# A change to a kernel

A Trainium2 kernel in raw Bass. Each change is traced through the code before it is run; then its result is given, and at the end why.

## The inputs

From the reference program:

~~~python
kernel_name = 'mk_flamingo_gated_d2_seqx_r4_d2bd43'
~~~

The reference program's inputs, by name, type and shape:

~~~text
x: float32 [128, 128, 256]
ctx_1024: float32 [128, 128, 256]
mask_BxSxS2_ik1: int32 [128, 128, 128]
g_xattn: float32 [2]
g_ffn: float32 [2]
L0_ffn_kernel: bfloat16 [256, 256]
L0_ffn_input_scale: float32 [1]
L0_ffn_kernel_scale: float32 [1]
L0_ffn_bias: bfloat16 [256]
L1_xattn_Wq: float32 [256, 256]
L1_xattn_bq: float32 [256]
L1_xattn_Wk: float32 [256, 256]
L1_xattn_bk: float32 [256]
L1_xattn_Wv: float32 [256, 256]
L1_xattn_bv: float32 [256]
L1_xattn_Wo: float32 [256, 256]
L1_xattn_bo: float32 [256]
L1_ffn_weight: float32 [256, 256]
L1_ffn_gamma: float32 [256]
L1_ffn_beta: float32 [256]
~~~

## The kernel

This version passes the check below. Parts that the changes do not touch are left out, as marked.

~~~python
from contextlib import ExitStack
import concourse.bass as bass
from concourse import mybir
FP32 = mybir.dt.float32
BF16 = mybir.dt.bfloat16
I32 = mybir.dt.int32
U32 = mybir.dt.uint32
ALU = mybir.AluOpType
ACT = mybir.ActivationFunctionType
AX = mybir.AxisListType
P = 128
D = 256
H = 16
DH = D // H
G = 4
HG = H // G
DC = D // P
VW = DH + 1
RING = 4
UNROLL = 2 * RING
EPS = 1e-5
SCALE = float(DH) ** -0.5
MASKED = -float(2 ** 100)
ROUND = 1.5 * 2.0 ** 23
# ... lines 25 to 29 left out
EXPONENT = 0x7F800000
QMAX = 127.0
THRESHOLD = 0.7
def build(nc, x, ctx, mask, g_xattn, g_ffn, f8_kernel, in_scale, kernel_scale, f8_bias,
          wq, bq, wk, bk, wv, bv, wo, bo, w_tern, gamma, beta, out):
    NB = x.shape[0]
# ... lines 36 to 39 left out
    def rows(v):
        return v.rearrange("(a n) -> a n", a=1).partition_broadcast(P)
    stack = ExitStack()
    with stack:
        def sb(name, shape, dt):
            return stack.enter_context(nc.sbuf_tensor(name, shape, dt))
        def ps(name, shape, dt):
            return stack.enter_context(nc.psum_tensor(name, shape, dt))
        def sem(name):
            return stack.enter_context(nc.semaphore(name))
        X = sb("X", [P, NB * D], FP32)
        identf = sb("identf", [P, P], FP32)
        ident = sb("ident", [P, P], BF16)
# ... lines 53 to 57 left out
        bqk_T = sb("bqk_T", [P, 4], FP32)
# ... lines 59 to 63 left out
        wqT, wkT, wvT, woT = wT
# ... lines 65 to 70 left out
        U = [sb(f"U{n}", [P, 4, P], FP32)[:, :, :] for n in range(RING)]
        UM = [sb(f"UM{n}", [P, 4, 2, P], FP32)[:, :, :, :] for n in range(RING)]
        a_probs = [sb(f"probs{n}", [P, H // 2, P], FP32)[:, :, :] for n in range(2)]
        spare = sb("spare", [P, 4 * D], FP32)
        a_t, a_e = spare[:, 0:2 * D], spare[:, 2 * D:4 * D]
        in_T = [spare[:, n * 2 * D:(n + 1) * 2 * D].rearrange("p (c t) -> p c t", c=4) for n in range(2)]
        a_ctx = [sb(f"ctx{n}", [P, D], FP32)[:, :] for n in range(RING)]
        a_xn = [sb(f"xn{n}", [P, D], FP32)[:, :] for n in range(2)]
        V = [sb(f"V{n}", [P, H, VW], FP32) for n in range(RING)]
        sh = sb("sh", [P, 4 * P], BF16)[:, :]
        ones_b = sb("ones_b", [P, P], BF16)[:, :]
        sh_T = [sb(f"sh_T{n}", [P, 4 * P], BF16)[:, :] for n in range(2)]
        attn_T = sb("attn_T", [P, G, P], FP32)
        st6 = sb("st6", [P, 6], FP32)
        st6f = sb("st6f", [P, 6], FP32)
        st6_b = [sb(f"st6_b{n}", [P, 12], FP32) for n in range(2)]
        nmax = sb("nmax", [P, H], FP32)
        rden = sb("rden", [P, H], FP32)
# ... lines 89 to 95 left out
        cn_nT = ff_xy[:, :, :].rearrange("p c n -> p (c n)").bitcast(FP32).rearrange("p (c t) -> p c t", c=DC)
        mask_i = [ff_qq[:, n, :].bitcast(I32) for n in range(2)]
        mask_b = [ff_qT2[:, n, :] for n in range(RING)]
# ... lines 99 to 110 left out
        max_pair = ps("bank_max", [P, 2, HG, P], FP32)
        exp_pair = ps("bank_exp", [P, 2, HG, P], FP32)
        bank_max = [max_pair[:, n, :, :] for n in range(2)]
        bank_exp = [exp_pair[:, n, :, :] for n in range(2)]
        bank_t = [ps(f"bank_t{n}", [P, 512], FP32) for n in range(2)]
        bank_o = ps("bank_o", [P, 512], FP32)
        bank_m = ps("bank_m", [P, 512], FP32)
        bank_tb = [b[:, :].bitcast(BF16) for b in bank_t]
# ... lines 119 to 125 left out
        CONSTS = 19
# ... lines 127 to 141 left out
        mask_in = [sem(f"mask_in{n}") for n in range(2)]
# ... lines 143 to 146 left out
        max_read = sem("max_read")
        shift_made = sem("shift_made")
        shift_Td = sem("shift_Td")
        shift_out = sem("shift_out")
        scores = sem("scores")
        probs_made = sem("probs_made")
        attn_made = sem("attn_made")
        attn_out = sem("attn_out")
        attn_back = sem("attn_back")
        attn_read = sem("attn_read")
# ... lines 157 to 174 left out
        mask_used = sem("mask_used")
        in_Td = sem("in_Td")
        in_out = sem("in_out")
        bv_made = sem("bv_made")
        bv_out = sem("bv_out")
        pair_read = sem("pair_read")
        n1_made = sem("n1_made")
# ... lines 182 to 186 left out
        qk_proj = sem("qk_proj")
        u_made = sem("u_made")
        v_proj = sem("v_proj")
        v_out = sem("v_out")
        cn_T = sem("cn_T")
        cn_out = sem("cn_out")
        y_made = sem("y_made")
        y_read = sem("y_read")
# ... lines 195 to 202 left out
        def steps(run, lo, hi, first, last, engine, close=lambda: None):
            def outside(i):
                run(i, i % UNROLL, lambda off: 0 <= i + off < NB)
                close()
            for i in range(lo, first):
                outside(i)
            with engine.Fori(first, last - UNROLL + 1, UNROLL) as i:
                for k in range(UNROLL):
                    run(i + k, (first + k) % UNROLL, lambda off: True)
                close()
            for i in range(last, hi):
                outside(i)
        A_LO, A_HI, A_FIRST, A_LAST = -7, NB + 9, 12, 12 + (NB - 20) // UNROLL * UNROLL
        B_LO, B_HI, B_FIRST, B_LAST = -5, NB + 8, 9, 9 + (NB - 16) // UNROLL * UNROLL
        def xs(b):
            if isinstance(b, int):
                return X[:, b * D:(b + 1) * D]
            return X[:, bass.ds(b * D, D)]
        def xs2(b):
            if isinstance(b, int):
                return X[:, b * D:(b + 2) * D]
            return X[:, bass.ds(b * D, 2 * D)]
        def at(t, b):
            return t[:, b, :] if isinstance(b, int) else t[:, bass.ds(b, 1), :].rearrange("p o n -> p (o n)")
        x_view = X[:, :].rearrange("p (b n) -> p b n", n=D)
        def cols2(t, b):
            return t[:, b:b + 2] if isinstance(b, int) else t[:, bass.ds(b, 2)]
        def at2(t, b):
            return t[:, b:b + 2, :] if isinstance(b, int) else t[:, bass.ds(b, 2), :]
        def xs_pair(b):
            if isinstance(b, int):
                return X[:, b * D:(b + 2) * D]
            return X[:, bass.ds(b * D, 2 * D)]
        def steps_c(run, lo, hi, first, last, engine, close=lambda: None):
            def outside(i):
                run(i, i % RING, lambda off: 0 <= i + off < NB // 2)
                close()
            for i in range(lo, first):
                outside(i)
            with engine.Fori(first, last - RING + 1, RING) as i:
                for k in range(RING):
                    run(i + k, (first + k) % RING, lambda off: True)
                close()
            for i in range(last, hi):
                outside(i)
        C_FIRST, C_LAST = 4, 4 + (NB // 2 - 8) // RING * RING
        def col(t, b, w=1):
            return t[:, b:b + 1] if isinstance(b, int) else t[:, bass.ds(b, 1)]
# ... lines 251 to 267 left out
            def step_a(i, k, live):
                if live(3):
                    if live(-1):
                        sp.wait_ge(slot_used, 1)
                        sp.sem_inc(slot_used, -1)
                    s = (k + 3) % RING
                    sp.dma_start(a_ctx[s], at(ctx_d, i + 3)).then_inc(ctx_in[s], 16)
                if live(7):
                    sp.dma_start(xs(i + 7), at(x_d, i + 7)).then_inc(x_in[(k + 7) % UNROLL], 16)
# ... lines 277 to 286 left out
            def step_b(i, k, live):
                if live(4):
                    s = k % RING
                    if live(0):
                        sp.wait_ge(ctx_done, 1)
                        sp.sem_inc(ctx_done, -1)
                    sp.dma_start(a_ctx[s], at(ctx_d, i + 4)).then_inc(ctx_in[s], 16)
                if live(3):
                    if live(1):
                        sp.wait_ge(mask_used, 1)
                        sp.sem_inc(mask_used, -1)
                    s = (k + 1) % 2
                    sp.dma_start(mask_i[s], at(mask_d, i + 3)).then_inc(mask_in[s], 16)
# ... lines 300 to 302 left out
            def step_c(i, k):
                sp.wait_ge(x_done, 1)
                sp.sem_inc(x_done, -1)
                sp.dma_start(at2(out_d, 2 * i), at2(x_view, 2 * i)).then_inc(stored[k], 16)
# ... lines 307 to 314 left out
            def mine(ins):
                own[0] += 1
                ins.then_inc(pool_own, 1)
            def settle():
                pool.wait_ge(pool_own, own[0])
            def hand_back():
                if not own[0]:
                    return
                pool.wait_ge(pool_own, own[0])
                pool.sem_inc(pool_own, -own[0])
                own[0] = 0
# ... lines 326 to 386 left out
            def step_b(i, k, live):
                odd = k % 2 == 1
                s = k // 2 % 2
                if odd and (live(3) or live(-7)):
                    pool.wait_ge(stats_made, 1)
                    pool.sem_inc(stats_made, -1)
                    mine(nc.gpsimd.tensor_tensor(a_var[:, :], a_stat[:, s, :, 1],
                                                 eps_col[:, 0:1].broadcast_to([P, 4]), ALU.add))
                    mine(nc.gpsimd.tensor_tensor(a_shift[:, s, :], zero_col[:, 0:1].broadcast_to([P, 4]),
                                                 a_stat[:, s, :, 0], ALU.subtract))
                    settle()
                    if live(7) or live(-3):
                        pool.sem_inc(pair_read, 1)
                    mine(nc.gpsimd.tensor_tensor(a_rstd[:, s, :], a_var[:, :],
                                                 eps_col[:, 1:2].broadcast_to([P, 4]), ALU.pow))
                    settle()
                    if live(-7):
                        mine(nc.gpsimd.tensor_tensor(cols2(rstd4, i - 7), a_rstd[:, s, 0:2],
                                                     zero_col[:, 0:1].broadcast_to([P, 2]), ALU.add))
                        f_ins = nc.gpsimd.tensor_tensor(cols2(shift4, i - 7), a_shift[:, s, 0:2], a_rstd[:, s, 0:2],
                                                        ALU.mult)
                        f_ins.then_inc(n2_ready, 1)
                    if live(3):
                        nc.gpsimd.tensor_tensor(a_shift[:, s, 2:4], a_shift[:, s, 2:4], a_rstd[:, s, 2:4], ALU.mult)\
                          .then_inc(n1_made, 1)
                if live(0):
                    mine(nc.gpsimd.tensor_tensor(xs(i), xs(i), bo_bc[:, :], ALU.add))
                if live(-7):
                    pool.wait_ge(n2_made, 1)
                    pool.sem_inc(n2_made, -1)
                    mine(nc.gpsimd.tensor_tensor(n2[k % 2], n2[k % 2], gamma_bc[:, :], ALU.mult))
                    settle()
                    nc.gpsimd.tensor_tensor(n2[k % 2], n2[k % 2], beta_bc[:, :], ALU.add).then_inc(n2_scaled, 1)
                if live(1):
                    s = (k + 1) % RING
                    pool.wait_ge(u_made, 1)
                    pool.sem_inc(u_made, -1)
                    if live(0):
                        settle()
                    mine(nc.gpsimd.tensor_scalar(UM[s][:, :, 0, :], U[s][:, :, :], heads_eo[:, 0:1], 0.0,
                                                 ALU.mult, ALU.add))
                    nc.gpsimd.tensor_scalar(UM[s][:, :, 1, :], U[s][:, :, :], heads_eo[:, 1:2], 0.0,
                                            ALU.mult, ALU.add).then_inc(m_made, 1)
# ... lines 430 to 436 left out
        def _(act):
# ... lines 438 to 446 left out
            def copy_attn():
                act.wait_ge(attn_made, 1)
                act.sem_inc(attn_made, -1)
                nc.scalar.activation(attn_T[:, :, :].rearrange("p g t -> p (g t)"), bank_o[:, :], ACT.Copy)\
                  .then_inc(attn_out, 1)
            def exp_pair_of(n):
                act.wait_ge(scores, 1)
                act.sem_inc(scores, -1)
                nc.scalar.activation(a_probs[n], exp_pair[:, :, :, :].rearrange("p i h t -> p (i h) t"), ACT.Exp,
                                     scale=SCALE).then_inc(probs_made, 1)
            def normed(dst, b, s, n):
                return nc.scalar.activation(dst, xs(b), ACT.Identity, bias=a_shift[:, s, n:n + 1],
                                            scale=a_rstd[:, s, n:n + 1])
            def step_a(i, k, live):
# ... lines 461 to 463 left out
                if live(1):
                    act.wait_ge(in_Td, 1)
                    act.sem_inc(in_Td, -1)
                    nc.scalar.activation(U[(k + 1) % RING][:, :, :].rearrange("p c t -> p (c t)"), bank_t[0][:, :], ACT.Copy)\
                      .then_inc(in_out, 1)
                if live(-1):
                    act.wait_ge(shift_Td, 1)
                    act.sem_inc(shift_Td, -1)
                    nc.scalar.activation(sh_T[(k + 1) % 2], bank_tb[1][:, 0:4 * P], ACT.Copy).then_inc(shift_out, 1)
                if odd and live(-7):
                    if live(-11):
# ... lines 475 to 478 left out
                    nc.scalar.activation(a_y[(k - 7) // 2 % 2].rearrange("p b n -> p (b n)"), bank_m[:, :], ACT.Copy,
                                         scale=scales[:, 3:4]).then_inc(y_out, 1)
                if odd and (live(3) or live(-5)):
                    act.wait_ge(norm_made, 1)
# ... lines 483 to 491 left out
                if not odd and live(-6):
# ... lines 493 to 495 left out
                    nc.scalar.activation(ff_qT2[:, :, :].rearrange("p c t -> p (c t)"), bank_tb[1][:, 4 * P:8 * P],
                                         ACT.Copy, scale=F8_UP).then_inc(fq_out, 1)
                if live(-2):
                    copy_attn()
            steps(step_a, A_LO, A_HI, A_FIRST, A_LAST, act)
            act.drain().then_inc(pass_ends[0], 1)
            act.wait_ge(pass_ends[0], 5)
            def step_b(i, k, live):
                odd = k % 2 == 1
                if live(-2):
                    exp_pair_of(1)
                if live(-1):
                    act.wait_ge(shift_Td, 1)
                    act.sem_inc(shift_Td, -1)
                    nc.scalar.activation(sh_T[(k + 1) % 2], bank_tb[1][:, 0:4 * P], ACT.Copy).then_inc(shift_out, 1)
                if not odd and live(2):
                    act.wait_ge(n1_made, 1)
                    act.sem_inc(n1_made, -1)
                    for n in range(2):
                        normed(a_xn[n], i + 2 + n, (k // 2 + 1) % 2, 2 + n).then_inc(xn_made, 1)
                if live(-7):
                    if odd:
                        act.wait_ge(n2_ready, 1)
                        act.sem_inc(n2_ready, -1)
                    if live(-9):
                        act.wait_ge(n2_used, 1)
                        act.sem_inc(n2_used, -1)
                    nc.scalar.activation(n2[k % 2], xs(i - 7), ACT.Identity, bias=col(shift4, i - 7),
                                         scale=col(rstd4, i - 7)).then_inc(n2_made, 1)
                if live(1):
                    act.wait_ge(v_proj, 1)
                    act.sem_inc(v_proj, -1)
                    nc.scalar.activation(V[(k + 1) % RING][:, :, 0:DH],
                                         bank_m[:, 0:D].rearrange("p (h d) -> p h d", d=DH), ACT.Copy)\
                      .then_inc(v_out, 1)
                if live(-2):
                    exp_pair_of(0)
                if live(-3):
                    act.wait_ge(cn_T, 1)
                    act.sem_inc(cn_T, -1)
                    nc.scalar.activation(cn_nT.rearrange("p c t -> p (c t)"), bank_t[1][:, D:2 * D], ACT.Copy)\
                      .then_inc(cn_out, 1)
                if live(-2):
                    copy_attn()
                if live(2):
                    act.wait_ge(in_Td, 1)
                    act.sem_inc(in_Td, -1)
                    if live(6):
                        act.sem_inc(ctx_done, 1)
                    nc.scalar.activation(in_T[k % 2].rearrange("p c t -> p (c t)"), bank_t[0][:, :], ACT.Copy)\
                      .then_inc(in_out, 1)
            steps(step_b, B_LO, B_HI, B_FIRST, B_LAST, act)
            act.drain().then_inc(pass_ends[1], 1)
            act.wait_ge(pass_ends[1], 5)
            def step_c(i, k, live):
# ... lines 551 to 564 left out
        def _(vec):
            own = [0]
            def mine(ins):
                own[0] += 1
                ins.then_inc(vec_own, 1)
                return own[0]
            def settle(n=None):
                vec.wait_ge(vec_own, own[0] if n is None else n)
            def hand_back():
                if not own[0]:
                    return
                vec.wait_ge(vec_own, own[0])
                vec.sem_inc(vec_own, -own[0])
                own[0] = 0
# ... lines 579 to 594 left out
            def round_f8(dst, t, e):
                mine(v.tensor_scalar(e.bitcast(U32), t.bitcast(U32), EXPONENT, None, ALU.bitwise_and))
                settle()
                mine(v.tensor_scalar(e, e, F8_LEAST, F8_ROUND, ALU.max, ALU.mult))
                settle()
                mine(v.tensor_tensor(t, t, e, ALU.add))
                settle()
                return v.tensor_tensor(dst, t, e, ALU.subtract)
# ... lines 603 to 652 left out
            def attn_normed():
                return v.tensor_tensor(attn[:, :].rearrange("p (h d) -> p h d", d=DH), bank_oh[:, :, 0:DH],
                                       rden[:, :].rearrange("p (h o) -> p h o", o=1).broadcast_to([P, H, DH]),
                                       ALU.mult)
            sh_v = sh.rearrange("p (b i r) -> p i b r", b=4, i=4)
            def max_pair_of(n, k2):
                vec.wait_ge(max_scores, 1)
                vec.sem_inc(max_scores, -1)
                return v.tensor_reduce(a_nmax[:, k2, n * H // 2:(n + 1) * H // 2],
                                       max_pair[:, :, :, :].rearrange("p i h t -> p (i h) t"), axis=AX.X,
                                       op=ALU.max, negate=True)
            def step_a(i, k, live):
# ... lines 665 to 716 left out
                if not odd and live(-8):
                    settle(n_y)
                    v.scalar_tensor_tensor(xs2(i - 8), y.rearrange("p b n -> p (b n)"), gate[:, 2:3],
                                           xs2(i - 8), ALU.mult, ALU.add).then_inc(y_used, 1)
                if live(0):
                    settle(n_hi)
# ... lines 723 to 743 left out
            steps(step_a, A_LO, A_HI, A_FIRST, A_LAST, vec, hand_back)
            vec.drain().then_inc(pass_ends[0], 1)
            vec.wait_ge(pass_ends[0], 5)
            def step_b(i, k, live):
                odd = k % 2 == 1
                s, n = (k + 1) // 2 % 2, (k + 1) % 2
                if live(-4):
                    vec.wait_ge(y_made, 1)
                    vec.sem_inc(y_made, -1)
                    n_x = mine(v.scalar_tensor_tensor(xs(i - 4), bank_m[:, D:2 * D], gate[:, 1:2], xs(i - 4),
# ... lines 754 to 758 left out
                    vec.sem_inc(y_read, 1)
                if live(5):
                    n_bn = mine(v.bn_stats(st6_b[n][:, 0:6], xs(i + 5)))
                if odd and (live(5) or live(-5)) and (live(1) or live(-9)):
                    vec.wait_ge(pair_read, 1)
                    vec.sem_inc(pair_read, -1)
                if live(-5):
# ... lines 766 to 778 left out
                if live(-8):
                    vec.wait_ge(n2_scaled, 1)
                    vec.sem_inc(n2_scaled, -1)
                    last = v.tensor_reduce(col(absmax, i - 8), n2[(k + 1) % 2], axis=AX.X, op=ALU.max,
                                           apply_absolute_value=True)
                    if live(-7 + 1):
                        last.then_inc(n2_used, 1)
                    else:
                        mine(last)
                if live(0):
                    max_pair_of(0, k % 2).then_inc(max_read, 1)
                if live(-3):
                    vec.wait_ge(attn_back, 1)
                    vec.sem_inc(attn_back, -1)
                    mine(v.reciprocal(rden[:, :], bank_oh[:, :, DH]))
                    settle()
                    attn_normed().then_inc(attn_read, 1)
                if live(1):
                    vec.wait_ge(mask_in[(k + 1) % 2], 16)
                    vec.sem_inc(mask_in[(k + 1) % 2], -16)
                    n_m = mine(v.tensor_scalar(mask_b[(k + 1) % RING], mask_i[(k + 1) % 2], 0.0, MASKED,
                                               ALU.is_equal, ALU.mult))
                    settle(n_m)
                    if live(3):
                        vec.sem_inc(mask_used, 1)
                if live(0):
                    n_max = mine(max_pair_of(1, k % 2))
                    settle(n_max)
                    vec.sem_inc(max_read, 1)
                    mine(v.tensor_copy(sh_v[:, :, :, 0], a_nmax[:, k % 2, :].rearrange("p (i b) -> p i b", i=4)))
                    settle()
                    v.tensor_tensor(sh_v[:, :, :, 1], a_nmax[:, k % 2, :].rearrange("p (i b) -> p i b", i=4),
                                    sh_v[:, :, :, 0], ALU.subtract).then_inc(shift_made, 1)
                if live(1):
                    vec.wait_ge(qk_proj, 1)
                    vec.sem_inc(qk_proj, -1)
                    v.tensor_tensor(U[(k + 1) % RING][:, :, :], bank_t[0][:, :].rearrange("p (c t) -> p c t", c=4),
                                    bqk_T[:, :].rearrange("p (c o) -> p c o", o=1).broadcast_to([P, 4, P]),
                                    ALU.add).then_inc(u_made, 1)
            steps(step_b, B_LO, B_HI, B_FIRST, B_LAST, vec, hand_back)
            v.tensor_reduce(nmax[:, 0:1], absmax[:, :], axis=AX.X, op=ALU.max).then_inc(scale_in, 1)
            vec.wait_ge(scale_all, 1)
# ... lines 821 to 832 left out
            def c_step(i, k, live):
                if live(0):
                    vec.wait_ge(fq_out, 1)
                    vec.sem_inc(fq_out, -1)
                    v.tensor_scalar(c_qT[k].rearrange("p c b t -> p (c b t)"), c_f[k].rearrange("p c b t -> p (c b t)"),
                                    ROUND, ROUND, ALU.add, ALU.subtract).then_inc(fq_made, 1)
                if live(-1):
                    vec.wait_ge(fy_made, 1)
                    vec.sem_inc(fy_made, -1)
                    v.scalar_tensor_tensor(xs_pair(2 * i - 2), bank_y[(k + 3) % RING],
                                           nmax[:, 4:5], xs_pair(2 * i - 2), ALU.mult, ALU.add).then_inc(x_done, 1)
                if live(3):
                    v.tensor_scalar(c_x[(k + 3) % RING][:, D:2 * D], xs(2 * i + 7), col(rstd4, 2 * i + 7),
                                    col(shift4, 2 * i + 7), ALU.mult, ALU.add).then_inc(c_centred_v, 1)
            steps_c(c_step, -3, NB // 2 + 1, C_FIRST, C_LAST, vec)
        @block.tensor
        def _(pe):
# ... lines 850 to 852 left out
            def weight_T(n):
                w = X[:, (NB - 10 + 2 * n) * D:(NB - 8 + 2 * n) * D]
                for ic in range(DC):
                    for oc in range(DC):
                        last = nc.tensor.transpose(
                            bank_t[n % 2][:, (ic * DC + oc) * P:(ic * DC + oc + 1) * P],
                            w[:, oc * D + ic * P:oc * D + (ic + 1) * P], identf[:, :])
                last.then_inc(set_w_T, 1)
# ... lines 861 to 864 left out
            pe.wait_ge(tern_sum, 1)
            mm(bank_m[:, 0:1], ones, nmax[:, 0:1], start=True, stop=True).then_inc(tern_tot, 1)
            pe.wait_ge(tern_sum, 2)
            mm(bank_m[:, 1:3], ones, nmax[:, 3:5], start=True, stop=True).then_inc(tern_tot, 1)
            pe.wait_ge(set_w_out, 4)
            weight_T(4)
# ... lines 871 to 876 left out
            def attn_transpose():
                pe.wait_ge(attn_out, 1)
                pe.sem_inc(attn_out, -1)
                for g in range(G):
                    last = nc.tensor.transpose(bank_o[:, g * P:(g + 1) * P], attn_T[:, g, :], identf[:, :])
                last.then_inc(attn_back, 1)
            def fill(n, now, before, ring, mask_now=None, mask_before=None):
                masked = mask_now is not None or mask_before is not None
                lo, hi = 2 * n, 2 * (1 - n)
                if now is not None and masked:
                    for b in range(2):
                        mm(max_pair[:, b, :, :], ident[:, :], mask_now.rearrange("p (o t) -> p o t", o=1)
                           .broadcast_to([P, HG, P]), start=True, stop=False, skip_group_check=True)
                if before is not None:
                    for r in (hi, hi + 1):
                        mm(exp_pair[:, r % 2, :, :], ones_b[32 * r:32 * r + 32, :],
                           sh_T[ring][32 * r:32 * r + 32, :], start=True, stop=False, skip_group_check=True)
                for c in range(DC):
                    if now is not None:
                        for r in (lo, lo + 1):
                            last = mm(max_pair[:, r % 2, 2 * c:2 * c + 2, :], U[now][32 * r:32 * r + 32, c, :],
                                      UM[now][32 * r:32 * r + 32, DC + c, :, :],
                                      start=not masked, stop=True, skip_group_check=True)
                        if c == DC - 1:
                            last.then_inc(max_scores, 1)
                    if before is not None:
                        for r in (hi, hi + 1):
                            last = mm(exp_pair[:, r % 2, 2 * c:2 * c + 2, :], U[before][32 * r:32 * r + 32, DC + c, :],
                                      UM[before][32 * r:32 * r + 32, c, :, :],
                                      start=False, stop=True, skip_group_check=True)
                        if c == DC - 1 and not masked:
                            last.then_inc(scores, 1)
                if before is not None and masked:
                    for b in range(2):
                        last = mm(exp_pair[:, b, :, :], mask_before, ident[:, :].rearrange("p (o t) -> p o t", o=1)
                                  .broadcast_to([P, HG, P]), start=False, stop=True, skip_group_check=True)
                    last.then_inc(scores, 1)
            def weigh_pair(k4, n):
                pe.wait_ge(probs_made, 1)
                pe.sem_inc(probs_made, -1)
                for c in range(DC):
                    for j in range(HG):
                        r, e = 2 * n + j // 2, j % 2
                        last = mm(bank_o[32 * j:32 * j + VW, (2 * c + n) * P:(2 * c + n + 1) * P],
                                  V[k4][:, 8 * c + 2 * r + e, :], a_probs[n][:, r % 2 * HG + 2 * c + e, :],
                                  start=True, stop=True)
                return last
            def step_a(i, k, live):
# ... lines 925 to 930 left out
                if live(-1):
                    pe.wait_ge(max_read, 1)
                    pe.sem_inc(max_read, -1)
                fill(0, now, before, k % 2)
# ... lines 935 to 950 left out
                if live(-1):
                    pe.wait_ge(shift_made, 1)
                    pe.sem_inc(shift_made, -1)
                    for b in range(4):
                        last = nc.tensor.transpose(bank_tb[1][:, b * P:(b + 1) * P], sh[:, b * P:(b + 1) * P],
                                                   ident[:, :])
                    last.then_inc(shift_Td, 1)
                if odd and live(-7):
                    for b in range(2):
# ... lines 960 to 963 left out
                if live(0):
                    pe.wait_ge(max_read, 1)
                    pe.sem_inc(max_read, -1)
                if live(-2):
                    pe.wait_ge(probs_made, 1)
                fill(1, now, before, k % 2)
                if live(-1):
                    pe.wait_ge(shift_out, 1)
                    pe.sem_inc(shift_out, -1)
                if live(-3):
                    pe.wait_ge(attn_read, 1)
                    pe.sem_inc(attn_read, -1)
                if live(-2):
# ... lines 977 to 986 left out
                if live(-2):
                    weigh_pair((k + 2) % RING, 0).then_inc(attn_made, 1)
            steps(step_a, A_LO, A_HI, A_FIRST, A_LAST, pe)
            pe.drain().then_inc(pass_ends[0], 1)
            pe.wait_ge(pass_ends[0], 5)
            def step_b(i, k, live):
                now = k % RING if live(0) else None
                before = (k + 2) % RING if live(-2) else None
                masks = (mask_b[k % RING] if live(0) else None, mask_b[(k + 2) % RING] if live(-2) else None)
                if live(-1):
                    pe.wait_ge(max_read, 1)
                    pe.sem_inc(max_read, -1)
                fill(0, now, before, k % 2, *masks)
                if live(-3):
                    attn_transpose()
                if live(-1):
                    pe.wait_ge(shift_made, 1)
                    pe.sem_inc(shift_made, -1)
                    for b in range(4):
                        last = nc.tensor.transpose(bank_tb[1][:, b * P:(b + 1) * P], sh[:, b * P:(b + 1) * P],
                                                   ident[:, :])
                    last.then_inc(shift_Td, 1)
                if live(-4):
                    pe.wait_ge(y_read, 1)
                    pe.sem_inc(y_read, -1)
                if live(1):
                    pe.wait_ge(in_out, 1)
                    pe.sem_inc(in_out, -1)
                    for c in range(DC):
                        last = mm(bank_m[:, 0:D], in_T[(k + 1) % 2][:, DC + c, :], wvT[:, c, :],
                                  start=c == 0, stop=c == DC - 1)
                    last.then_inc(v_proj, 1)
                if live(0):
                    pe.wait_ge(max_read, 1)
                    pe.sem_inc(max_read, -1)
                if live(-2):
                    pe.wait_ge(probs_made, 1)
                fill(1, now, before, k % 2, *masks)
                if live(1):
                    for n in range(2 * DC):
                        for c in range(DC):
                            last = mm(bank_t[0][:, n * P:(n + 1) * P], wT[n // DC][:, c, n % DC * P:(n % DC + 1) * P],
                                      in_T[(k + 1) % 2][:, n // DC * DC + c, :], start=c == 0, stop=c == DC - 1)
                    last.then_inc(qk_proj, 1)
                if live(-1):
                    pe.wait_ge(shift_out, 1)
                    pe.sem_inc(shift_out, -1)
                if live(-3):
                    pe.wait_ge(attn_read, 1)
                    pe.sem_inc(attn_read, -1)
                if live(-2):
# ... lines 1038 to 1040 left out
                        last = nc.tensor.transpose(bank_t[1][:, D + c * P:D + (c + 1) * P], attn[:, c * P:(c + 1) * P],
                                                   identf[:, :])
                    last.then_inc(cn_T, 1)
                if live(-2):
                    weigh_pair((k + 2) % RING, 0).then_inc(attn_made, 1)
                if live(1):
                    pe.wait_ge(v_out, 1)
                    pe.sem_inc(v_out, -1)
                if live(-3):
                    pe.wait_ge(cn_out, 1)
                    pe.sem_inc(cn_out, -1)
                    for c in range(DC):
                        last = mm(bank_m[:, D:2 * D], cn_nT[:, c, :], woT[:, c, :], start=c == 0, stop=c == DC - 1)
                    last.then_inc(y_made, 1)
                if live(1):
                    pe.wait_ge(m_made, 1)
                    pe.sem_inc(m_made, -1)
# ... lines 1058 to 1065 left out
                        last = nc.tensor.transpose(bank_t[0][:, n * P:(n + 1) * P],
                                                   src[:, (n % DC) * P:(n % DC + 1) * P], identf[:, :])
                    last.then_inc(in_Td, 1)
            steps(step_b, B_LO, B_HI, B_FIRST, B_LAST, pe)
            pe.drain().then_inc(pass_ends[1], 1)
            pe.wait_ge(pass_ends[1], 5)
            def step_c(i, k, live):
# ... lines 1073 to 1091 left out
INPUTS = ['x', 'ctx_1024', 'mask_BxSxS2_ik1', 'g_xattn', 'g_ffn', 'L0_ffn_kernel', 'L0_ffn_input_scale',
# ... lines 1093 to 1095 left out
def kernel(**inputs):
# ... lines 1097 to 1101 left out
    for name in INPUTS:
        a = np.ascontiguousarray(inputs[name])
        arrays[f"in_{name}"] = a
        args.append(nc.dram_tensor(f"in_{name}", a.shape, mybir.dt.from_np(a.dtype), kind="ExternalInput").ap())
    shape = arrays["in_x"].shape
    args.append(nc.dram_tensor("out_y", shape, FP32, kind="ExternalOutput").ap())
# ... lines 1108 to 1111 left out
~~~

## The check

Each version is built for the chip and then run in the instruction-level simulator with its race detector on. The run must end, and the outputs must be finite and agree with the reference within bounds. A version can fail by a data race, a semaphore race, a deadlock, NaN or inf, wrong values, a read of memory that it has not written, or a refusal by the build. The simulator fills memory that was never written with NaN and refuses most reads of bytes that still belong to an earlier tile. The race detector takes semaphore waits and drains, with what follows from them, as order. Queue order serves between TensorE's matmuls and transposes, except in the row-tile case below; on another engine it does not order a compute instruction's write after an earlier compute instruction's read, whatever the distance. It also counts as data races, when nothing orders them, two engines on one PSUM bank and 32-partition quadrant, reads included; two matmuls from different row tiles of one tiling mode into one bank and quadrant; and two Pool instructions in which different Q7 cores both read or both write the same 16 partitions, the cores being counted from each operand's start partition. A wait on an engine's compute instruction covers its earlier compute instructions. Most reads of SBUF or PSUM bytes last written under another tensor's name are refused, padding included.

## Change 1, to the kernel above

~~~diff
--- before.py
+++ after.py
@@ -79,7 +79,9 @@
         V = [sb(f"V{n}", [P, H, VW], FP32) for n in range(RING)]
         sh = sb("sh", [P, 4 * P], BF16)[:, :]
         ones_b = sb("ones_b", [P, P], BF16)[:, :]
-        sh_T = [sb(f"sh_T{n}", [P, 4 * P], BF16)[:, :] for n in range(2)]
+        sh_mask_T = [sb(f"sh_T{n}", [P, 5 * P], BF16)[:, :] for n in range(2)]
+        sh_T = [t[:, 0:4 * P] for t in sh_mask_T]
+        mask_T = [t[:, 4 * P:5 * P] for t in sh_mask_T]
         attn_T = sb("attn_T", [P, G, P], FP32)
         st6 = sb("st6", [P, 6], FP32)
         st6f = sb("st6f", [P, 6], FP32)
@@ -175,6 +177,11 @@
         mask_used = sem("mask_used")
         in_Td = sem("in_Td")
         in_out = sem("in_out")
+        primed = sem("primed")
+        max_seeded = sem("max_seeded")
+        exp_seeded = sem("exp_seeded")
+        mask_T_made = sem("mask_T_made")
+        act_own = sem("act_own")
         bv_made = sem("bv_made")
         bv_out = sem("bv_out")
         pair_read = sem("pair_read")
@@ -500,14 +507,32 @@
             steps(step_a, A_LO, A_HI, A_FIRST, A_LAST, act)
             act.drain().then_inc(pass_ends[0], 1)
             act.wait_ge(pass_ends[0], 5)
+            act.wait_ge(primed, 1)
+            act.sem_inc(primed, -1)
+            def seed_exp(ring):
+                nc.scalar.activation(exp_pair[:, :, :, :].rearrange("p i h t -> p (i h) t"),
+                                     mask_T[ring].rearrange("p (o t) -> p o t", o=1).broadcast_to([P, H // 2, P]),
+                                     ACT.Copy).then_inc(exp_seeded, 1)
+            def exp_settled(n):
+                act.wait_ge(scores, 1)
+                act.sem_inc(scores, -1)
+                nc.scalar.activation(a_probs[n], exp_pair[:, :, :, :].rearrange("p i h t -> p (i h) t"), ACT.Exp,
+                                     scale=SCALE).then_inc(act_own, 1)
+            def probs_settled():
+                act.wait_ge(act_own, 1)
+                act.sem_inc(act_own, -1)
+                act.sem_inc(probs_made, 1)
             def step_b(i, k, live):
                 odd = k % 2 == 1
                 if live(-2):
-                    exp_pair_of(1)
+                    exp_settled(1)
                 if live(-1):
                     act.wait_ge(shift_Td, 1)
                     act.sem_inc(shift_Td, -1)
-                    nc.scalar.activation(sh_T[(k + 1) % 2], bank_tb[1][:, 0:4 * P], ACT.Copy).then_inc(shift_out, 1)
+                    nc.scalar.activation(sh_mask_T[(k + 1) % 2], bank_tb[1][:, 0:5 * P], ACT.Copy).then_inc(shift_out, 1)
+                if live(-2):
+                    probs_settled()
+                    seed_exp(k % 2)
                 if not odd and live(2):
                     act.wait_ge(n1_made, 1)
                     act.sem_inc(n1_made, -1)
@@ -529,14 +554,21 @@
                                          bank_m[:, 0:D].rearrange("p (h d) -> p h d", d=DH), ACT.Copy)\
                       .then_inc(v_out, 1)
                 if live(-2):
-                    exp_pair_of(0)
+                    exp_settled(0)
                 if live(-3):
                     act.wait_ge(cn_T, 1)
                     act.sem_inc(cn_T, -1)
                     nc.scalar.activation(cn_nT.rearrange("p c t -> p (c t)"), bank_t[1][:, D:2 * D], ACT.Copy)\
                       .then_inc(cn_out, 1)
-                if live(-2):
-                    copy_attn()
+                if live(-1):
+                    if live(-2):
+                        probs_settled()
+                    else:
+                        act.wait_ge(mask_T_made, 1)
+                        act.sem_inc(mask_T_made, -1)
+                    seed_exp((k + 1) % 2)
+                elif live(-2):
+                    probs_settled()
                 if live(2):
                     act.wait_ge(in_Td, 1)
                     act.sem_inc(in_Td, -1)
@@ -544,6 +576,8 @@
                         act.sem_inc(ctx_done, 1)
                     nc.scalar.activation(in_T[k % 2].rearrange("p c t -> p (c t)"), bank_t[0][:, :], ACT.Copy)\
                       .then_inc(in_out, 1)
+                if live(-2):
+                    copy_attn()
             steps(step_b, B_LO, B_HI, B_FIRST, B_LAST, act)
             act.drain().then_inc(pass_ends[1], 1)
             act.wait_ge(pass_ends[1], 5)
@@ -744,6 +778,12 @@
             steps(step_a, A_LO, A_HI, A_FIRST, A_LAST, vec, hand_back)
             vec.drain().then_inc(pass_ends[0], 1)
             vec.wait_ge(pass_ends[0], 5)
+            vec.wait_ge(primed, 1)
+            vec.sem_inc(primed, -1)
+            def seed_max(ring):
+                v.tensor_copy(max_pair[:, :, :, :].rearrange("p i h t -> p (i h) t"),
+                              mask_b[ring].rearrange("p (o t) -> p o t", o=1).broadcast_to([P, H // 2, P]))\
+                 .then_inc(max_seeded, 1)
             def step_b(i, k, live):
                 odd = k % 2 == 1
                 s, n = (k + 1) // 2 % 2, (k + 1) % 2
@@ -759,6 +799,29 @@
                     vec.sem_inc(y_read, 1)
                 if live(5):
                     n_bn = mine(v.bn_stats(st6_b[n][:, 0:6], xs(i + 5)))
+                if live(0):
+                    n_max = mine(max_pair_of(0, k % 2))
+                    settle(n_max)
+                    seed_max(k % RING)
+                if live(-3):
+                    vec.wait_ge(attn_back, 1)
+                    vec.sem_inc(attn_back, -1)
+                    mine(v.reciprocal(rden[:, :], bank_oh[:, :, DH]))
+                    settle()
+                    attn_normed().then_inc(attn_read, 1)
+                if live(1):
+                    vec.wait_ge(mask_in[(k + 1) % 2], 16)
+                    vec.sem_inc(mask_in[(k + 1) % 2], -16)
+                    n_m = mine(v.tensor_scalar(mask_b[(k + 1) % RING], mask_i[(k + 1) % 2], 0.0, MASKED,
+                                               ALU.is_equal, ALU.mult))
+                    vec.wait_ge(qk_proj, 1)
+                    vec.sem_inc(qk_proj, -1)
+                    settle(n_m)
+                    if live(3):
+                        vec.sem_inc(mask_used, 1)
+                    v.tensor_tensor(U[(k + 1) % RING][:, :, :], bank_t[0][:, :].rearrange("p (c t) -> p c t", c=4),
+                                    bqk_T[:, :].rearrange("p (c o) -> p c o", o=1).broadcast_to([P, 4, P]),
+                                    ALU.add).then_inc(u_made, 1)
                 if odd and (live(5) or live(-5)) and (live(1) or live(-9)):
                     vec.wait_ge(pair_read, 1)
                     vec.sem_inc(pair_read, -1)
@@ -781,40 +844,20 @@
                     vec.sem_inc(n2_scaled, -1)
                     last = v.tensor_reduce(col(absmax, i - 8), n2[(k + 1) % 2], axis=AX.X, op=ALU.max,
                                            apply_absolute_value=True)
-                    if live(-7 + 1):
+                    if live(-6):
                         last.then_inc(n2_used, 1)
                     else:
                         mine(last)
                 if live(0):
-                    max_pair_of(0, k % 2).then_inc(max_read, 1)
-                if live(-3):
-                    vec.wait_ge(attn_back, 1)
-                    vec.sem_inc(attn_back, -1)
-                    mine(v.reciprocal(rden[:, :], bank_oh[:, :, DH]))
-                    settle()
-                    attn_normed().then_inc(attn_read, 1)
-                if live(1):
-                    vec.wait_ge(mask_in[(k + 1) % 2], 16)
-                    vec.sem_inc(mask_in[(k + 1) % 2], -16)
-                    n_m = mine(v.tensor_scalar(mask_b[(k + 1) % RING], mask_i[(k + 1) % 2], 0.0, MASKED,
-                                               ALU.is_equal, ALU.mult))
-                    settle(n_m)
-                    if live(3):
-                        vec.sem_inc(mask_used, 1)
-                if live(0):
                     n_max = mine(max_pair_of(1, k % 2))
                     settle(n_max)
-                    vec.sem_inc(max_read, 1)
+                if live(1):
+                    seed_max((k + 1) % RING)
+                if live(0):
                     mine(v.tensor_copy(sh_v[:, :, :, 0], a_nmax[:, k % 2, :].rearrange("p (i b) -> p i b", i=4)))
                     settle()
                     v.tensor_tensor(sh_v[:, :, :, 1], a_nmax[:, k % 2, :].rearrange("p (i b) -> p i b", i=4),
                                     sh_v[:, :, :, 0], ALU.subtract).then_inc(shift_made, 1)
-                if live(1):
-                    vec.wait_ge(qk_proj, 1)
-                    vec.sem_inc(qk_proj, -1)
-                    v.tensor_tensor(U[(k + 1) % RING][:, :, :], bank_t[0][:, :].rearrange("p (c t) -> p c t", c=4),
-                                    bqk_T[:, :].rearrange("p (c o) -> p c o", o=1).broadcast_to([P, 4, P]),
-                                    ALU.add).then_inc(u_made, 1)
             steps(step_b, B_LO, B_HI, B_FIRST, B_LAST, vec, hand_back)
             v.tensor_reduce(nmax[:, 0:1], absmax[:, :], axis=AX.X, op=ALU.max).then_inc(scale_in, 1)
             vec.wait_ge(scale_all, 1)
@@ -880,23 +923,21 @@
                 for g in range(G):
                     last = nc.tensor.transpose(bank_o[:, g * P:(g + 1) * P], attn_T[:, g, :], identf[:, :])
                 last.then_inc(attn_back, 1)
-            def fill(n, now, before, ring, mask_now=None, mask_before=None):
-                masked = mask_now is not None or mask_before is not None
+            def fill(n, now, before, ring, seeded=False):
                 lo, hi = 2 * n, 2 * (1 - n)
-                if now is not None and masked:
-                    for b in range(2):
-                        mm(max_pair[:, b, :, :], ident[:, :], mask_now.rearrange("p (o t) -> p o t", o=1)
-                           .broadcast_to([P, HG, P]), start=True, stop=False, skip_group_check=True)
-                if before is not None:
+                def add_shift(start):
                     for r in (hi, hi + 1):
-                        mm(exp_pair[:, r % 2, :, :], ones_b[32 * r:32 * r + 32, :],
-                           sh_T[ring][32 * r:32 * r + 32, :], start=True, stop=False, skip_group_check=True)
+                        last = mm(exp_pair[:, r % 2, :, :], ones_b[32 * r:32 * r + 32, :],
+                                  sh_T[ring][32 * r:32 * r + 32, :], start=start, stop=False, skip_group_check=True)
+                    return last
+                if before is not None and not seeded:
+                    add_shift(True)
                 for c in range(DC):
                     if now is not None:
                         for r in (lo, lo + 1):
                             last = mm(max_pair[:, r % 2, 2 * c:2 * c + 2, :], U[now][32 * r:32 * r + 32, c, :],
                                       UM[now][32 * r:32 * r + 32, DC + c, :, :],
-                                      start=not masked, stop=True, skip_group_check=True)
+                                      start=not seeded, stop=True, skip_group_check=True)
                         if c == DC - 1:
                             last.then_inc(max_scores, 1)
                     if before is not None:
@@ -904,13 +945,10 @@
                             last = mm(exp_pair[:, r % 2, 2 * c:2 * c + 2, :], U[before][32 * r:32 * r + 32, DC + c, :],
                                       UM[before][32 * r:32 * r + 32, c, :, :],
                                       start=False, stop=True, skip_group_check=True)
-                        if c == DC - 1 and not masked:
+                        if c == DC - 1 and not seeded:
                             last.then_inc(scores, 1)
-                if before is not None and masked:
-                    for b in range(2):
-                        last = mm(exp_pair[:, b, :, :], mask_before, ident[:, :].rearrange("p (o t) -> p o t", o=1)
-                                  .broadcast_to([P, HG, P]), start=False, stop=True, skip_group_check=True)
-                    last.then_inc(scores, 1)
+                if before is not None and seeded:
+                    add_shift(False).then_inc(scores, 1)
             def weigh_pair(k4, n):
                 pe.wait_ge(probs_made, 1)
                 pe.sem_inc(probs_made, -1)
@@ -989,48 +1027,57 @@
             steps(step_a, A_LO, A_HI, A_FIRST, A_LAST, pe)
             pe.drain().then_inc(pass_ends[0], 1)
             pe.wait_ge(pass_ends[0], 5)
+            for b in bank_max + bank_exp:
+                last = mm(b, ident[:, :], ident[:, :].rearrange("p (o t) -> p o t", o=1).broadcast_to([P, HG, P]),
+                          start=True, stop=True, skip_group_check=True)
+            last.then_inc(primed, 2)
             def step_b(i, k, live):
                 now = k % RING if live(0) else None
                 before = (k + 2) % RING if live(-2) else None
-                masks = (mask_b[k % RING] if live(0) else None, mask_b[(k + 2) % RING] if live(-2) else None)
-                if live(-1):
-                    pe.wait_ge(max_read, 1)
-                    pe.sem_inc(max_read, -1)
-                fill(0, now, before, k % 2, *masks)
+                if live(0):
+                    pe.wait_ge(max_seeded, 1)
+                    pe.sem_inc(max_seeded, -1)
+                if live(-2):
+                    pe.wait_ge(exp_seeded, 1)
+                    pe.sem_inc(exp_seeded, -1)
+                fill(0, now, before, k % 2, True)
                 if live(-3):
                     attn_transpose()
                 if live(-1):
                     pe.wait_ge(shift_made, 1)
                     pe.sem_inc(shift_made, -1)
                     for b in range(4):
-                        last = nc.tensor.transpose(bank_tb[1][:, b * P:(b + 1) * P], sh[:, b * P:(b + 1) * P],
-                                                   ident[:, :])
-                    last.then_inc(shift_Td, 1)
-                if live(-4):
-                    pe.wait_ge(y_read, 1)
-                    pe.sem_inc(y_read, -1)
+                        nc.tensor.transpose(bank_tb[1][:, b * P:(b + 1) * P], sh[:, b * P:(b + 1) * P], ident[:, :])
+                    nc.tensor.transpose(bank_tb[1][:, 4 * P:5 * P], mask_b[(k + 3) % RING], ident[:, :])\
+                      .then_inc(shift_Td, 1)
                 if live(1):
                     pe.wait_ge(in_out, 1)
                     pe.sem_inc(in_out, -1)
-                    for c in range(DC):
-                        last = mm(bank_m[:, 0:D], in_T[(k + 1) % 2][:, DC + c, :], wvT[:, c, :],
-                                  start=c == 0, stop=c == DC - 1)
-                    last.then_inc(v_proj, 1)
-                if live(0):
-                    pe.wait_ge(max_read, 1)
-                    pe.sem_inc(max_read, -1)
-                if live(-2):
-                    pe.wait_ge(probs_made, 1)
-                fill(1, now, before, k % 2, *masks)
-                if live(1):
                     for n in range(2 * DC):
                         for c in range(DC):
                             last = mm(bank_t[0][:, n * P:(n + 1) * P], wT[n // DC][:, c, n % DC * P:(n % DC + 1) * P],
                                       in_T[(k + 1) % 2][:, n // DC * DC + c, :], start=c == 0, stop=c == DC - 1)
                     last.then_inc(qk_proj, 1)
+                if live(-4):
+                    pe.wait_ge(y_read, 1)
+                    pe.sem_inc(y_read, -1)
+                if live(1):
+                    for c in range(DC):
+                        last = mm(bank_m[:, 0:D], in_T[(k + 1) % 2][:, DC + c, :], wvT[:, c, :],
+                                  start=c == 0, stop=c == DC - 1)
+                    last.then_inc(v_proj, 1)
+                if live(0):
+                    pe.wait_ge(max_seeded, 1)
+                    pe.sem_inc(max_seeded, -1)
+                if live(-2):
+                    pe.wait_ge(exp_seeded, 1)
+                    pe.sem_inc(exp_seeded, -1)
+                fill(1, now, before, k % 2, True)
                 if live(-1):
                     pe.wait_ge(shift_out, 1)
                     pe.sem_inc(shift_out, -1)
+                    if not live(-2):
+                        pe.sem_inc(mask_T_made, 1)
                 if live(-3):
                     pe.wait_ge(attn_read, 1)
                     pe.sem_inc(attn_read, -1)
@@ -1041,17 +1088,6 @@
                         last = nc.tensor.transpose(bank_t[1][:, D + c * P:D + (c + 1) * P], attn[:, c * P:(c + 1) * P],
                                                    identf[:, :])
                     last.then_inc(cn_T, 1)
-                if live(-2):
-                    weigh_pair((k + 2) % RING, 0).then_inc(attn_made, 1)
-                if live(1):
-                    pe.wait_ge(v_out, 1)
-                    pe.sem_inc(v_out, -1)
-                if live(-3):
-                    pe.wait_ge(cn_out, 1)
-                    pe.sem_inc(cn_out, -1)
-                    for c in range(DC):
-                        last = mm(bank_m[:, D:2 * D], cn_nT[:, c, :], woT[:, c, :], start=c == 0, stop=c == DC - 1)
-                    last.then_inc(y_made, 1)
                 if live(1):
                     pe.wait_ge(m_made, 1)
                     pe.sem_inc(m_made, -1)
@@ -1066,6 +1102,17 @@
                         last = nc.tensor.transpose(bank_t[0][:, n * P:(n + 1) * P],
                                                    src[:, (n % DC) * P:(n % DC + 1) * P], identf[:, :])
                     last.then_inc(in_Td, 1)
+                if live(-2):
+                    weigh_pair((k + 2) % RING, 0).then_inc(attn_made, 1)
+                if live(1):
+                    pe.wait_ge(v_out, 1)
+                    pe.sem_inc(v_out, -1)
+                if live(-3):
+                    pe.wait_ge(cn_out, 1)
+                    pe.sem_inc(cn_out, -1)
+                    for c in range(DC):
+                        last = mm(bank_m[:, D:2 * D], cn_nT[:, c, :], woT[:, c, :], start=c == 0, stop=c == DC - 1)
+                    last.then_inc(y_made, 1)
             steps(step_b, B_LO, B_HI, B_FIRST, B_LAST, pe)
             pe.drain().then_inc(pass_ends[1], 1)
             pe.wait_ge(pass_ends[1], 5)
~~~

### Trace

1. Hunks in diff order.
- `sh_T` tiles become `[P, 5*P]` bf16, with views `sh_T` and `mask_T`.
- Five semaphores are added: `primed`, `max_seeded`, `exp_seeded`, `mask_T_made`, `act_own`.
- Scalar pass B: waits on `primed`; adds `seed_exp`, `exp_settled`, `probs_settled`; the shift copy widens to 5*P; `copy_attn` moves last.
- Vector pass B: waits on `primed`; adds `seed_max`; the first max, attention and mask/U blocks move earlier; `max_read` goes.
- `fill`: the mask matmuls go, and a seeded form uses start=False with the shift last.
- Tensor pass B: a priming matmul per max/exp bank; seed waits; a mask transpose into `bank_tb[1]`; q/k before V; `weigh_pair(.., 0)` and the y projection move last.

2. Space and operands. The two tiles grow by 256 bytes each per partition. `bank_tb[1][:, 0:5*P]` is 640 of 1024 bf16 columns. Seeds read bf16 SBUF and write fp32 PSUM, which Vector and Scalar may do. The broadcast shape `[P, 8, 128]` equals the output shape on both.

3. Do start=False matmuls add onto the seed? The Trainium skill, "PSUM — Partial Sum Buffer", says Vector and Scalar writes leave the written bits alone, and that a matmul without first_mm adds where the bit is set. Priming runs `mm(b, ident, ...)` with start=True over `bank_max + bank_exp`, four banks of 512 fp32 on 128 partitions, so every bit becomes set. Afterwards pass B writes these banks only with start=False, so nothing clears them. The stale-bit suspicion closes on that priming loop.

4. Priming order. PE drains and waits `pass_ends[0]` at 5, so readers of pass A are finished. `last.then_inc(primed, 2)` is on the last of four in-order matmuls. Scalar and Vector each wait for 1 and subtract 1. Could one subtraction starve the other? The value goes 0, 2, 1, 0; both waits pass in either order, and each implies priming finished. Vector's subtraction is not ordered with Scalar's wait. It cannot change what meets that wait, since one instruction makes both counts. Whether the detector objects to two consumers of one semaphore is not settled by this arithmetic, so a residual risk stays.

5. Max seeds by hand. At i=-1, live(1) holds and live(0) does not: `mask_b[0]` is written, `settle(n_m)` passes, `seed_max(0)` gives 1. At i=0 PE takes it, fill(0) raises `max_scores`; Vector reduces, `settle(n_max)`, seeds slot 0 again. PE takes that before fill(1); Vector reduces, settles and seeds slot 1 for tile 1. At i=NB-1 live(1) is false, so no count is left over. Each step uses two and each tile receives two. Read-before-overwrite on Vector is closed by `settle(n_max)`; PE against Vector by `max_seeded`.

6. Exp seeds. At i=1, live(-1) without live(-2): Scalar copies tile 0 to `sh_mask_T[0]` (k=1), raising `shift_out`; PE waits that and does `pe.sem_inc(mask_T_made, 1)`; Scalar waits it and seeds ring 0. At i=2 PE takes the seed, fill(0) adds pair 1 of tile 0 and `sh_T[0]`. Scalar exponentiates, copies tile 1 into ring 1, waits `act_own`, then seeds ring 0. PE fill(1) uses it. Scalar exponentiates pair 0, waits `act_own`, and seeds ring 1, written earlier in the same step. Does that read see its write? `act_own` comes from a later Scalar instruction, and the wait covers earlier ones. At i=NB+1 the `elif` publishes probabilities with no further seed. Counts balance.

7. Overwrite of `sh_mask_T[(k+1)%2]`. PE read it in fill(1) of step i-1, before the transposes behind `shift_Td`. Scalar's own mid-step seed of i-1 read it; the following `exp_settled(0)` and its `act_own` wait cover that. Both close.

8. Mask transpose into bytes 1024–1279 of `bank_t[1]`. The cn transposes use fp32 columns D:2D, bytes 1024–2047, so the two overlap. Within a step Scalar reads all 5*P columns, then PE waits `shift_out` before cn transposes. PE waits `cn_out` before the y projection, hence before the next step's mask transpose. The overlap is ordered both ways. The bf16 transpose has an even run on a word boundary and overwrites, so pairing is right.

9. `mask_b[(k+3)%RING]` is tile i-1. At i=8 (k=0) that is slot 3, tile 7. Vector writes tile i+1 into the slot of tile i-3, which PE last read at step i-2; `max_scores` of step i covers it. Vector's seed reads were settled steps before. PE's new read is behind `shift_made`, a later Vector instruction than the mask write.

10. Row tiles and banks. In seeded fill(0), rows 0,1 go to max banks 0,1 and rows 2,3 to exp banks 1's pair by `r % 2`; `add_shift` uses the same r and bank as the score matmuls. Fill(1) uses other row tiles in these banks, but a seed wait between them orders completion. No two row tiles meet in a bank.

11. Step 10 should say exp banks 0 and 1 for r=2,3; the finding stays.

12. Values. Formerly exp summed shift, scores, then mask; now mask, scores, shift. An unmasked cell starts from 0. A masked cell at -2^100 absorbs scores and exponentiates to 0. A row wholly masked has max -2^100, shift 2^100, sum 0, exp 1, as before. The transposed mask matches the former `mask_before` as stationary operand times identity.

13. Removed waits. The bare `probs_made` wait kept fill(1) off exp banks; `exp_seeded` follows `act_own` and replaces it. `max_read` is replaced by `max_seeded`. Probabilities are published after `act_own`, and `weigh_pair` consumes one per call; the pair-1 call lies in left-out lines.

14. Deadlock walk, middle step i. Vector: `y_made` from PE's i-1 tail; max of fill(0); seed; `attn_back`, needing `attn_out` from Scalar's i-1 tail; `qk_proj`, needing `in_out` from i-1 and `shift_made` from i-1. All come earlier. PE then waits `y_read`, raised at Vector's step start, and the second seeds. Scalar gives the second exp seed before waiting `n2_ready`, so Vector reaching statistics later makes no cycle. Scalar waits `v_proj`, before fill(1), then `scores`, then `cn_T`, then `in_Td`. PE sends `in_Td` after `m_made`, and Pool needs `u_made`, `n2_made` and statistics, none needing `in_Td` of this step. Scalar's final `attn_made` wait matches PE's moved `weigh_pair`. `v_out` and `cn_out` precede it on Scalar.

15. Moved PSUM accesses. q/k writes `bank_t[0]` after `in_out`; Vector reads after `qk_proj`; input transposes follow `m_made`, downstream of `u_made`. `bank_m`: V follows `y_read`, the y projection follows `v_out`. `bank_o`: the copy is behind `attn_made`, and PE next writes after `attn_out`. U slot i-3 was last read at step i-1.

16. Weighing: parts of step_b are left out, so neighbours in statistics are not verified. The riskiest new access is the start=False matmul onto seeded banks, closed by the priming matmuls and seed semaphores. The remaining concern is `primed` with two consumers. The forecast is a pass.

Verdict before the run: it passes the check (chance of passing: 69 in 100).

### Result

The version passed the check. It also gave the right result on a Trainium2 chip.

## Why change 1 passed

A near version failed with a data race:

~~~text
RaceCondition: Single-core race (core 0)
READ(sh_T0) without proper synchronization with prior op WRITE(sh_T0) which is Activation instruction #1040, but this READ is only synchronized with Activation instructions through #1039.
Prior Instruction I-2823 : ACT Activation out=[dt.bfloat16@sh_T0_set:[[640, 128], [1, 640]]] in=[dt.bfloat16@bank_t1_set:[[1024, 128], [1, 640]], 0, 1, 0] func=ActivationFunctionType.Copy  update:S[shift_out]++1
Current Instruction I-2827 : ACT Activation out=[dt.float32@bank_exp_set:[[1024, 128], [1, 1024]]] in=[dt.bfloat16@sh_T0_set+512:[[640, 128], [0, 8], [1, 128]], 0, 1, 0] func=ActivationFunctionType.Copy  update:S[exp_seeded]++1
~~~

From that version to this one:

~~~diff
--- before.py
+++ after.py
@@ -181,4 +181,6 @@
         max_seeded = sem("max_seeded")
         exp_seeded = sem("exp_seeded")
+        mask_T_made = sem("mask_T_made")
+        act_own = sem("act_own")
         bv_made = sem("bv_made")
         bv_out = sem("bv_out")
@@ -512,13 +514,24 @@
                                      mask_T[ring].rearrange("p (o t) -> p o t", o=1).broadcast_to([P, H // 2, P]),
                                      ACT.Copy).then_inc(exp_seeded, 1)
+            def exp_settled(n):
+                act.wait_ge(scores, 1)
+                act.sem_inc(scores, -1)
+                nc.scalar.activation(a_probs[n], exp_pair[:, :, :, :].rearrange("p i h t -> p (i h) t"), ACT.Exp,
+                                     scale=SCALE).then_inc(act_own, 1)
+            def probs_settled():
+                act.wait_ge(act_own, 1)
+                act.sem_inc(act_own, -1)
+                act.sem_inc(probs_made, 1)
             def step_b(i, k, live):
                 odd = k % 2 == 1
                 if live(-2):
-                    exp_pair_of(1)
-                    seed_exp(k % 2)
+                    exp_settled(1)
                 if live(-1):
                     act.wait_ge(shift_Td, 1)
                     act.sem_inc(shift_Td, -1)
                     nc.scalar.activation(sh_mask_T[(k + 1) % 2], bank_tb[1][:, 0:5 * P], ACT.Copy).then_inc(shift_out, 1)
+                if live(-2):
+                    probs_settled()
+                    seed_exp(k % 2)
                 if not odd and live(2):
                     act.wait_ge(n1_made, 1)
@@ -542,5 +555,5 @@
                       .then_inc(v_out, 1)
                 if live(-2):
-                    exp_pair_of(0)
+                    exp_settled(0)
                 if live(-3):
                     act.wait_ge(cn_T, 1)
@@ -549,5 +562,12 @@
                       .then_inc(cn_out, 1)
                 if live(-1):
+                    if live(-2):
+                        probs_settled()
+                    else:
+                        act.wait_ge(mask_T_made, 1)
+                        act.sem_inc(mask_T_made, -1)
                     seed_exp((k + 1) % 2)
+                elif live(-2):
+                    probs_settled()
                 if live(2):
                     act.wait_ge(in_Td, 1)
@@ -1057,4 +1077,6 @@
                     pe.wait_ge(shift_out, 1)
                     pe.sem_inc(shift_out, -1)
+                    if not live(-2):
+                        pe.sem_inc(mask_T_made, 1)
                 if live(-3):
                     pe.wait_ge(attn_read, 1)
~~~

The easiest place to break is Scalar reading `mask_T` back out of the tile it has just copied. `seed_exp((k + 1) % 2)` reads the slot written by the `sh_mask_T[(k + 1) % 2]` copy of the same step. The message states the rule: the earlier write was instruction #1040, and the read was synchronized only through #1039. Scalar queue order does not cover this read after write.

The named pair is that copy (`shift_out`) and a seed (`exp_seeded`) at offset 512 in `sh_T0`. Likely it is step i=1. There live(-2) is false, and the near version had no wait on the copy before the seed.

This version adds PE's `pe.sem_inc(mask_T_made, 1)`, issued after PE's wait on `shift_out`, and Scalar waits on it. From i=2 the copy precedes `exp_settled(0)`. Its `act_own` increment, awaited in `probs_settled`, covers earlier Scalar instructions, the copy among them. The same wait orders each Exp read of `exp_pair` before the seed that overwrites it. The near version lacked that order too, though its message does not name that pair.

The accumulation rests on the PSUM page: Vector and Scalar writes leave the written bits alone. The priming matmuls set them, and every later matmul that pass B's `fill` issues there uses start=False. The chip result agrees.

The trace in hindsight. The forecast was right. Step 6 decided it: it followed the i=1 path through `shift_out` and `mask_T_made`, and then the i=2 path through `act_own`. Step 10's "rows 2,3 to exp banks 1's pair" is false: r=2 and r=3 go to exp banks 0 and 1, as step 11 says. Step 13's pair-1 `weigh_pair` call and step 14's claim that none of the statistics needs this step's `in_Td` rested on left-out lines. The result settles that the checker accepts two consumers of `primed`, the doubt of steps 4 and 16, and that no deadlock hides in the omitted parts for the shape run.

To carry over. When a change makes an engine other than TensorE read back a tile that it has just written, find a semaphore wait covering that write or an explicit drain of that engine on every path, including the first trip where the usual producer is not live.
